# A change to a kernel

A Trainium2 kernel in Tile for eight cores. Each change is traced through the code before it is run; then its result is given, and at the end why.

## The inputs

From the reference program:

~~~python
kernel_name = 'mk_sandwich_d1_jaxref_r8_72153a'
~~~

The reference program's inputs, by name, type and shape, before any split over the cores:

~~~text
L0_attn_x: bfloat16 [2, 2048, 128]
L0_attn_wq: bfloat16 [128, 1024]
L0_attn_wk_down: bfloat16 [128, 64]
L0_attn_wv_down: bfloat16 [128, 64]
L0_attn_wk_up: bfloat16 [32, 128]
L0_attn_wv_up: bfloat16 [32, 128]
L0_attn_wo: bfloat16 [1024, 128]
L0_ffn_w1_w: bfloat16 [512, 128]
L0_ffn_w1_s: bfloat16 [512]
L0_ffn_w2_w: bfloat16 [512, 128]
L0_ffn_w2_s: bfloat16 [512]
L0_ffn_h1_w: bfloat16 [512, 512]
L0_ffn_h1_s: bfloat16 [512]
L0_ffn_h2_w: bfloat16 [512, 512]
L0_ffn_h2_s: bfloat16 [512]
L0_ffn_w3_w: bfloat16 [128, 512]
L0_ffn_w3_s: bfloat16 [128]
~~~

## The kernel

This version passes the check below.

~~~python
import numpy as np
import concourse.bass as bass
import concourse.tile as tile
from concourse import mybir
from concourse.libnrt import PhysicalAddress, get_dma_mask_from_physical, logical_to_physical_core_id
ACT = mybir.ActivationFunctionType
ALU = mybir.AluOpType
F32 = mybir.dt.float32
BF16 = mybir.dt.bfloat16
EPS = 1e-5
SCALE = 128.0 ** -0.5
def _mask(src, dst):
    return 0xFFFF if src == dst else get_dma_mask_from_physical(src, dst)
def _phys(arm, r):
    return logical_to_physical_core_id(arm.logical - arm.logical % 8 + r, arm.node_id_4)
def root_of(arm):
    dst = _phys(arm, 0)
    return PhysicalAddress.from_phys(dst, node_id=arm.node_id_4), _mask(_phys(arm, arm.logical % 8), dst)
def total_inc(arm):
    return sum(_mask(_phys(arm, r), _phys(arm, 0)).bit_count() for r in range(8))
def input_shard_spec():
    return {"L0_attn_x": ("core_a", None, None)}
def kernel(tc, ins, outs):
    nc = tc.nc
    V, S, G, PE = nc.vector, nc.scalar, nc.gpsimd, nc.tensor
    out = outs[0]
    x = ins["L0_attn_x"]
    cidx = V.snap(V.partition_id() % 4, min_val=0, max_val=3)
    import contextlib
    st = contextlib.ExitStack()
    with st:
        cp = st.enter_context(tc.sbuf_pool(name="const", bufs=1))
        wk = st.enter_context(tc.sbuf_pool(name="work", bufs=2))
        pp = st.enter_context(tc.sbuf_pool(name="probs", bufs=4))
        ps_s = st.enter_context(tc.psum_pool(name="ps_s", bufs=2))
        ps_v = st.enter_context(tc.psum_pool(name="ps_v", bufs=1))
        ps_m = st.enter_context(tc.psum_pool(name="ps_m", bufs=3))
        def const(shape, dt, name):
            return cp.tile(shape, dt, name=name)
        def misc(shape, dt):
            return ps_m.tile(shape, dt, name="misc", tag="misc")
        x_sb = [const([128, 4, 128], BF16, f"x{j}") for j in range(4)]
        xv = x[0].rearrange("(j p c) d -> j p c d", j=4, p=128)
        wq_sb = const([128, 1024], BF16, "wq")
        wkd = const([128, 64], BF16, "wkd")
        wvd = const([128, 64], BF16, "wvd")
        wku = const([32, 128], BF16, "wku")
        wvu = const([32, 128], BF16, "wvu")
        wo_sb = const([128, 8, 128], BF16, "wo")
        nc.sync.dma_start(out=x_sb[0][:], in_=xv[0])
        nc.scalar.dma_start(out=wq_sb[:], in_=ins["L0_attn_wq"][:, :])
        nc.sync.dma_start(out=wku[:], in_=ins["L0_attn_wk_up"][:, :])
        nc.scalar.dma_start(out=wkd[:], in_=ins["L0_attn_wk_down"][:, :])
        nc.sync.dma_start(out=wvd[:], in_=ins["L0_attn_wv_down"][:, :])
        nc.sync.dma_start(out=x_sb[1][:], in_=xv[1])
        nc.sync.dma_start(out=x_sb[2][:], in_=xv[2])
        nc.sync.dma_start(out=x_sb[3][:], in_=xv[3])
        nc.sync.dma_start(out=wvu[:], in_=ins["L0_attn_wv_up"][:, :])
        nc.sync.dma_start(out=wo_sb[:], in_=ins["L0_attn_wo"].rearrange("(h e) d -> e h d", e=128))
        wn, sc = {}, {}
        for n in ("w1", "w2", "h1", "h2"):
            src = ins[f"L0_ffn_{n}_w"]
            w = const([128, 4, src.shape[1]], BF16, f"{n}n")
            nc.sync.dma_start(out=w[:], in_=src.rearrange("(p t) i -> p t i", t=4))
            s = const([128, 4], BF16, f"{n}s")
            nc.sync.dma_start(out=s[:], in_=ins[f"L0_ffn_{n}_s"].rearrange("(p t) -> p t", t=4))
            wn[n], sc[n] = w, s
        w3n = const([128, 512], BF16, "w3n")
        nc.sync.dma_start(out=w3n[:], in_=ins["L0_ffn_w3_w"][:, :])
        s3 = const([128, 1], BF16, "s3")
        nc.sync.dma_start(out=s3[:], in_=ins["L0_ffn_w3_s"].rearrange("(p t) -> p t", t=1))
        ident = const([128, 128], BF16, "ident")
        V.memset(ident[:], 1.0)
        G.affine_select(out=ident[:], in_=ident[:], compare_op=ALU.is_equal, fill=0.0,
                        base=0, pattern=[[-1, 128]], channel_multiplier=1)
        nhalf = const([128, 4], F32, "nhalf")
        V.memset(nhalf[:], -0.5)
        mask4 = const([128, 4, 32], BF16, "mask4")
        V.memset(mask4[:], 1.0)
        for cp_ in range(4):
            blk = mask4[32 * cp_:32 * cp_ + 32]
            G.affine_select(out=blk, in_=blk, compare_op=ALU.is_ge, fill=0.0,
                            base=-cp_, pattern=[[1, 4], [4, 32]], channel_multiplier=-4)
        mask = const([128, 32], BF16, "mask")
        V.tensor_copy(mask[:], mask4[:, bass.ds(cidx, 1), :].rearrange("p o q -> p (o q)"))
        KT = [const([128, 512], BF16, f"KT{j}") for j in range(4)]
        QT = [const([128, 4, 128], BF16, f"QT{j}") for j in range(4)]
        VL = [const([128, 4, 2, 33], BF16, f"VL{j}") for j in range(4)]
        for j in range(4):
            G.memset(VL[j][:, :, :, 32:33], 1.0)
        dg = [[const([128, 2, 4, 128], BF16, f"dg{a}{t}") for t in range(4)] for a in range(2)]
        for a in range(2):
            for t in range(1, 4):
                G.memset(dg[a][t][:, :, :, 0:32 * t], 0.0)
        wk4 = const([128, 2, 2, 32], BF16, "wk4")
        V.memset(wk4[:], 0.0)
        V.tensor_copy(wk4[:, :, 0, :], wkd[:].rearrange("p (g l) -> p g l", g=2))
        wkuT = const([128, 32], BF16, "wkuT")
        wqT = const([128, 8, 128], BF16, "wqT")
        wqk = const([128, 4, 2, 2, 32], BF16, "wqk")
        G.memset(wqk[:], 0.0)
        def prep_wqk():
            t = misc([128, 512], BF16)
            PE.transpose(t[:, 0:32], wku[:], ident[0:32, 0:32])
            S.copy(wkuT[:], t[:, 0:32])
            for hh in range(2):
                t = misc([128, 4, 128], BF16)
                for h in range(4):
                    PE.transpose(t[:, h, :], wq_sb[:, (4 * hh + h) * 128:(4 * hh + h + 1) * 128], ident[:])
                S.copy(wqT[:, 4 * hh:4 * hh + 4, :], t[:])
            t = misc([128, 2, 4, 32], F32)
            for h in range(8):
                PE.matmul(t[:, h // 4, h % 4, :], lhsT=wqT[:, h, :], rhs=wkuT[:], start=True, stop=True)
            S.copy(wqk[:, :, :, 0, :], t[:].rearrange("p g r l -> p r g l"))
        wvuT = const([128, 32], BF16, "wvuT")
        wvo = const([128, 2, 128], BF16, "wvo")
        def prep_wvo():
            t = misc([128, 512], BF16)
            PE.transpose(t[:, 0:32], wvu[:], ident[0:32, 0:32])
            V.tensor_copy(wvuT[:], t[:, 0:32])
            t = misc([128, 2, 128], F32)
            for h in range(8):
                g, r = h // 4, h % 4
                PE.matmul(t[32 * r:32 * r + 32, g, :], lhsT=wvuT[:], rhs=wo_sb[:, h, :], start=True, stop=True)
            m = wk.tile([128, 2], F32, name="wvom")
            V.tensor_reduce(m[:], t[:], axis=mybir.AxisListType.X, op=ALU.add)
            V.tensor_scalar(m[:], m[:], -1.0 / 128, None, op0=ALU.mult)
            for g in range(2):
                V.tensor_scalar(wvo[:, g, :], t[:, g, :], m[:, g:g + 1], None, op0=ALU.add)
        wT = {n: const([128, 4, 128], BF16, f"{n}T") for n in ("w1", "w2", "w3")}
        for n in ("h1", "h2"):
            wT[n] = const([128, 4, 4, 128], BF16, f"{n}T")
        def prep_ffn(n):
            if n == "w3":
                dgm = const([128, 128], BF16, "dg_w3")
                G.tensor_tensor(dgm[:], ident[:], s3[:].to_broadcast([128, 128]), op=ALU.mult)
                cen = const([128, 128], BF16, "cen_w3")
                G.memset(cen[:], -1.0 / 128)
                G.tensor_tensor(cen[:], cen[:], s3[:].to_broadcast([128, 128]), op=ALU.mult)
                t = misc([128, 4, 128], F32)
                wv = w3n[:].rearrange("d (p t) -> d t p", t=4)
                for ti in range(4):
                    PE.matmul(t[:, ti, :], lhsT=wv[:, ti, :], rhs=dgm[:], start=True, stop=False)
                    PE.matmul(t[:, ti, :], lhsT=wv[:, ti, :], rhs=cen[:], start=False, stop=True)
                V.tensor_copy(wT[n][:], t[:])
                return
            dgm = const([128, 4, 128], BF16, f"dg_{n}")
            if n == "w2":
                s = const([128, 4], BF16, "w2sh")
                G.tensor_scalar(s[:], sc[n][:], 0.5, None, op0=ALU.mult)
            else:
                s = sc[n]
            for t in range(4):
                G.tensor_tensor(dgm[:, t, :], ident[:], s[:, t:t + 1].to_broadcast([128, 128]), op=ALU.mult)
            if n in ("w1", "w2"):
                t = misc([128, 4, 128], F32)
                for to in range(4):
                    PE.matmul(t[:, to, :], lhsT=wn[n][:, to, :], rhs=dgm[:, to, :], start=True, stop=True)
                V.tensor_copy(wT[n][:], t[:])
            else:
                for ti in range(4):
                    t = misc([128, 4, 128], F32)
                    for to in range(4):
                        wv = wn[n][:, to, :].rearrange("o (p t) -> o t p", t=4)
                        PE.matmul(t[:, to, :], lhsT=wv[:, ti, :], rhs=dgm[:, to, :], start=True, stop=True)
                    V.tensor_copy(wT[n][:, ti], t[:])
        def rstd_of(var_ap, n, nm):
            r = wk.tile([128, n], F32, name=f"r_{nm}")
            e = wk.tile([128, n], F32, name=f"e_{nm}")
            V.tensor_scalar(e[:], var_ap, EPS, None, op0=ALU.add)
            G.tensor_tensor(r[:], e[:], nhalf[:, 0:n], op=ALU.pow)
            return r
        def prep_chunk(j):
            stt = wk.tile([128, 4, 6], F32, name="stt")
            mv = wk.tile([128, 4, 2], F32, name="mv")
            xn = wk.tile([128, 4, 128], BF16, name="xn")
            for c in range(4):
                V.bn_stats(stt[:, c, :], x_sb[j][:, c, :])
            for c in range(4):
                V.bn_aggr(mv[:, c, :], stt[:, c, :])
            r = rstd_of(mv[:, :, 1], 4, "ln0")
            tp = misc([128, 4, 128], BF16)
            for c in range(4):
                V.tensor_scalar(xn[:, c, :], x_sb[j][:, c, :], mv[:, c, 0:1], r[:, c:c + 1],
                                op0=ALU.subtract, op1=ALU.mult)
                PE.transpose(tp[:, c, :], xn[:, c, :], ident[:])
            xnT = wk.tile([128, 4, 4, 32], BF16, name="xnT")
            xqT = wk.tile([128, 128], BF16, name="xqT")
            V.tensor_copy(xqT[:], tp[:, bass.ds(cidx, 1), :].rearrange("p o q -> p (o q)"))
            V.tensor_copy(xnT[:], tp[:].rearrange("d c (t p) -> d t c p", t=4))
            kp = misc([128, 512], F32)
            PE.matmul(kp[:], lhsT=wk4[:].rearrange("p a b l -> p (a b l)"),
                      rhs=xnT[:].rearrange("d t c p -> d (t c p)"), start=True, stop=True)
            V.tensor_copy(KT[j][:], kp[:])
            qp = misc([128, 4, 128], F32)
            for r_ in range(4):
                PE.matmul(qp[:, r_, :], lhsT=wqk[:, r_].rearrange("p a b l -> p (a b l)"), rhs=xqT[:],
                          start=True, stop=True)
            V.tensor_copy(QT[j][:], qp[:])
            vp = misc([128, 4, 2, 32], F32)
            for t in range(4):
                PE.matmul(vp[:, t].rearrange("k g l -> k (g l)"), lhsT=xnT[:, t].rearrange("d c p -> d (c p)"),
                          rhs=wvd[:], start=True, stop=True)
            V.tensor_copy(VL[j][:, :, :, 0:32], vp[:])
        def attn(j):
            tiles = [(j, t, True) for t in range(4)] + [(k, t, False) for k in range(j) for t in range(4)]
            pv = ps_v.tile([128, 8, 33], F32, name="pv")
            sp = {}
            def emit_s(n):
                jk, t, diag = tiles[n]
                q0 = 32 * t if diag else 0
                w = 4 * (128 - q0)
                sp[n] = ps_s.tile([128, 2, 512], F32, name="sps")
                for g in range(2):
                    PE.matmul(sp[n][:, g, 0:w], lhsT=KT[jk][64 * g:64 * g + 64, t * 128:(t + 1) * 128],
                              rhs=QT[j][64 * g:64 * g + 64, :, q0:128], start=True, stop=True)
            emit_s(0)
            for n, (jk, t, diag) in enumerate(tiles):
                if n + 1 < len(tiles):
                    emit_s(n + 1)
                q0 = 32 * t if diag else 0
                w = 4 * (128 - q0)
                if diag:
                    P = dg[j % 2][t]
                else:
                    P = pp.tile([128, 2, 4, 128], BF16, name="P")
                S.activation(P[:, :, :, q0:128], sp[n][:, :, 0:w].rearrange("k g (r q) -> k g r q", r=4),
                             ACT.Exp, scale=SCALE)
                if diag:
                    pm = P[:, :, :, q0:q0 + 32].rearrange("k g r q -> k (g r) q")
                    G.tensor_tensor(pm, pm, mask[:, None, :].to_broadcast([128, 8, 32]), op=ALU.mult)
                for h in range(8):
                    g, r = h // 4, h % 4
                    PE.matmul(pv[:, h, :], lhsT=P[:, g, r, :], rhs=VL[jk][:, t, g, :],
                              start=(n == 0 and h == 0), stop=(n == len(tiles) - 1), skip_group_check=True)
            rc = wk.tile([128, 8], F32, name="rc")
            V.reciprocal(rc[:], pv[:, :, 32])
            on = wk.tile([128, 8, 32], BF16, name="on")
            V.tensor_tensor(on[:], pv[:, :, 0:32], rc[:, :, None].to_broadcast([128, 8, 32]), op=ALU.mult)
            return on
        x2s = [const([128, 128], F32, f"x2_{j}") for j in range(4)]
        xfT = [const([128, 128], BF16, f"xfT{j}") for j in range(4)]
        def post(j, on):
            tp = misc([128, 2, 128], BF16)
            for g in range(2):
                PE.transpose(tp[:, g, :], on[:, 4 * g:4 * g + 4, :].rearrange("q r l -> q (r l)"), ident[:])
            onT = wk.tile([128, 2, 128], BF16, name="onT")
            V.tensor_copy(onT[:], tp[:])
            ap_ = misc([128, 128], F32)
            for g in range(2):
                PE.matmul(ap_[:], lhsT=onT[:, g, :], rhs=wvo[:, g, :], start=(g == 0), stop=(g == 1))
            s6 = wk.tile([128, 6], F32, name="s6")
            mv = wk.tile([128, 2], F32, name="mv1")
            V.bn_stats(s6[:], ap_[:])
            V.bn_aggr(mv[:], s6[:])
            r = rstd_of(mv[:, 1:2], 1, "ln1")
            V.scalar_tensor_tensor(x2s[j][:], ap_[:], r[:, 0:1],
                                   x_sb[j][:, bass.ds(cidx, 1), :].rearrange("p o d -> p (o d)"),
                                   op0=ALU.mult, op1=ALU.add)
            s6 = wk.tile([128, 6], F32, name="s6")
            mv = wk.tile([128, 2], F32, name="mv2")
            V.bn_stats(s6[:], x2s[j][:])
            V.bn_aggr(mv[:], s6[:])
            r = rstd_of(mv[:, 1:2], 1, "ln2")
            xf = wk.tile([128, 128], BF16, name="xf")
            V.tensor_scalar(xf[:], x2s[j][:], mv[:, 0:1], r[:, 0:1], op0=ALU.subtract, op1=ALU.mult)
            tp = misc([128, 128], BF16)
            PE.transpose(tp[:], xf[:], ident[:])
            V.tensor_copy(xfT[j][:], tp[:])
        hA = [const([128, 4, 128], BF16, f"hA{j}") for j in range(4)]
        def ffn1(j):
            pa = misc([128, 4, 128], F32)
            for t in range(4):
                PE.matmul(pa[:, t, :], lhsT=wT["w1"][:, t, :], rhs=xfT[j][:], start=True, stop=True)
            pb = misc([128, 4, 128], F32)
            for t in range(4):
                PE.matmul(pb[:, t, :], lhsT=wT["w2"][:, t, :], rhs=xfT[j][:], start=True, stop=True)
            th = wk.tile([128, 4, 128], F32, name="th")
            S.activation(th[:], pa[:], ACT.Tanh, scale=0.5)
            u = wk.tile([128, 4, 128], F32, name="u")
            V.scalar_tensor_tensor(u[:], th[:], 1.0, pa[:], op0=ALU.add, op1=ALU.mult)
            V.tensor_tensor(hA[j][:], u[:], pb[:], op=ALU.mult)
        def ffn2(j, dst):
            h = hA[j]
            for n in ("h1", "h2"):
                ph = misc([128, 4, 128], F32)
                for to in range(4):
                    for ti in range(4):
                        PE.matmul(ph[:, to, :], lhsT=wT[n][:, ti, to, :], rhs=h[:, ti, :],
                                  start=(ti == 0), stop=(ti == 3))
                h = wk.tile([128, 4, 128], BF16, name=f"g{n}")
                S.activation(h[:], ph[:], ACT.Gelu)
            pf = misc([128, 128], F32)
            for ti in range(4):
                PE.matmul(pf[:], lhsT=h[:, ti, :], rhs=wT["w3"][:, ti, :], start=(ti == 0), stop=(ti == 3))
            s6 = wk.tile([128, 6], F32, name="s6")
            mv = wk.tile([128, 2], F32, name="mv3")
            V.bn_stats(s6[:], pf[:])
            V.bn_aggr(mv[:], s6[:])
            r = rstd_of(mv[:, 1:2], 1, "ln3")
            V.scalar_tensor_tensor(dst, pf[:], r[:, 0:1], x2s[j][:], op0=ALU.mult, op1=ALU.add)
        gat = const([128, 4, 8, 128], BF16, "gat")
        G.memset(gat[:], 0.0)
        res = const([128, 4, 128], BF16, "res")
        prep_wqk()
        prep_chunk(0)
        on = attn(0)
        prep_wvo()
        post(0, on)
        prep_chunk(1)
        on = attn(1)
        post(1, on)
        for n in ("w1", "w2", "h1", "h2", "w3"):
            prep_ffn(n)
        prep_chunk(2)
        on = attn(2)
        post(2, on)
        prep_chunk(3)
        for j in range(3):
            ffn1(j)
        on = attn(3)
        post(3, on)
        ffn1(3)
        with tc.collective(replica_groups=[list(range(8))], shared_outs=[gat[:]], sems=4) as cc:
            for j in range(4):
                ffn2(j, res[:, j, :])
            for j in range(4):
                for arm in tc.SwitchCoreId([mybir.EngineType.Pool]):
                    rank = arm.logical % 8
                    root, emask = root_of(arm)
                    cc.remote_dma(gat[:, j, rank, :], res[:, j, :], remote_sem=cc.sems[j],
                                  pid=root.pnc, routing_id=root.rid, dma_engine_mask=emask)
                    if rank == 0:
                        cc.wait_inc(cc.sems[j], total_inc(arm), acquire=[gat[:, j]])
            for j in range(4):
                nc.sync.dma_start(
                    out=out.rearrange("b (j i c) d -> j i b (c d)", j=4, i=128)[j],
                    in_=gat[:, j].rearrange("i (b c) d -> i b (c d)", b=2))
~~~

## The check

Each version is built for the chip and then run in the instruction-level simulator with its race detector on. The run must end, and the outputs must be finite and agree with the reference within bounds. A version can fail by a data race, a semaphore race, a deadlock, NaN or inf, wrong values, a read of memory that it has not written, or a refusal by the build. The simulator fills memory that was never written with NaN and refuses most reads of bytes that still belong to an earlier tile. Tile gives a tile its slot at its first write; tiles of one tag take their slots in the order in which the code first writes them, while other ready work may be reordered; a deadlock over slots is found when the kernel is built.

## Change 1, to the kernel above

~~~diff
--- before.py
+++ after.py
@@ -48,11 +48,11 @@
         wvu = const([32, 128], BF16, "wvu")
         wo_sb = const([128, 8, 128], BF16, "wo")
         nc.sync.dma_start(out=x_sb[0][:], in_=xv[0])
+        nc.scalar.dma_start(out=wku[:], in_=ins["L0_attn_wk_up"][:, :])
         nc.scalar.dma_start(out=wq_sb[:], in_=ins["L0_attn_wq"][:, :])
-        nc.sync.dma_start(out=wku[:], in_=ins["L0_attn_wk_up"][:, :])
-        nc.scalar.dma_start(out=wkd[:], in_=ins["L0_attn_wk_down"][:, :])
-        nc.sync.dma_start(out=wvd[:], in_=ins["L0_attn_wv_down"][:, :])
+        nc.sync.dma_start(out=wkd[:], in_=ins["L0_attn_wk_down"][:, :])
         nc.sync.dma_start(out=x_sb[1][:], in_=xv[1])
+        nc.scalar.dma_start(out=wvd[:], in_=ins["L0_attn_wv_down"][:, :])
         nc.sync.dma_start(out=x_sb[2][:], in_=xv[2])
         nc.sync.dma_start(out=x_sb[3][:], in_=xv[3])
         nc.sync.dma_start(out=wvu[:], in_=ins["L0_attn_wv_up"][:, :])
@@ -75,31 +75,42 @@
                         base=0, pattern=[[-1, 128]], channel_multiplier=1)
         nhalf = const([128, 4], F32, "nhalf")
         V.memset(nhalf[:], -0.5)
-        mask4 = const([128, 4, 32], BF16, "mask4")
-        V.memset(mask4[:], 1.0)
-        for cp_ in range(4):
-            blk = mask4[32 * cp_:32 * cp_ + 32]
-            G.affine_select(out=blk, in_=blk, compare_op=ALU.is_ge, fill=0.0,
-                            base=-cp_, pattern=[[1, 4], [4, 32]], channel_multiplier=-4)
-        mask = const([128, 32], BF16, "mask")
-        V.tensor_copy(mask[:], mask4[:, bass.ds(cidx, 1), :].rearrange("p o q -> p (o q)"))
+        epst = const([128, 1], F32, "epst")
+        V.memset(epst[:], EPS)
+        wk4 = const([128, 2, 2, 32], BF16, "wk4")
+        V.memset(wk4[:], 0.0)
+        wqk = const([128, 4, 2, 2, 32], BF16, "wqk")
+        V.memset(wqk[:], 0.0)
+        warm = const([128, 2], F32, "warm")
+        S.activation(warm[:, 0:1], epst[:], ACT.Sqrt)
         KT = [const([128, 512], BF16, f"KT{j}") for j in range(4)]
         QT = [const([128, 4, 128], BF16, f"QT{j}") for j in range(4)]
         VL = [const([128, 4, 2, 33], BF16, f"VL{j}") for j in range(4)]
         for j in range(4):
-            G.memset(VL[j][:, :, :, 32:33], 1.0)
+            V.memset(VL[j][:, :, :, 32:33], 1.0)
         dg = [[const([128, 2, 4, 128], BF16, f"dg{a}{t}") for t in range(4)] for a in range(2)]
-        for a in range(2):
+        for t in range(1, 4):
+            V.memset(dg[0][t][:, :, :, 0:32 * t], 0.0)
+        mask4 = const([128, 4, 32], BF16, "mask4")
+        V.memset(mask4[:], 1.0)
+        mask = const([128, 32], BF16, "mask")
+        gat = const([128, 4, 8, 128], BF16, "gat")
+        res = const([128, 4, 128], BF16, "res")
+        def late_consts():
+            for cp_ in range(4):
+                blk = mask4[32 * cp_:32 * cp_ + 32]
+                G.affine_select(out=blk, in_=blk, compare_op=ALU.is_ge, fill=0.0,
+                                base=-cp_, pattern=[[1, 4], [4, 32]], channel_multiplier=-4)
+            V.tensor_copy(mask[:], mask4[:, bass.ds(cidx, 1), :].rearrange("p o q -> p (o q)"))
+        def late_memsets():
             for t in range(1, 4):
-                G.memset(dg[a][t][:, :, :, 0:32 * t], 0.0)
-        wk4 = const([128, 2, 2, 32], BF16, "wk4")
-        V.memset(wk4[:], 0.0)
-        V.tensor_copy(wk4[:, :, 0, :], wkd[:].rearrange("p (g l) -> p g l", g=2))
+                G.memset(dg[1][t][:, :, :, 0:32 * t], 0.0)
+        def gat_memset(j):
+            G.memset(gat[:, j], 0.0)
         wkuT = const([128, 32], BF16, "wkuT")
         wqT = const([128, 8, 128], BF16, "wqT")
-        wqk = const([128, 4, 2, 2, 32], BF16, "wqk")
-        G.memset(wqk[:], 0.0)
         def prep_wqk():
+            V.tensor_copy(wk4[:, :, 0, :], wkd[:].rearrange("p (g l) -> p g l", g=2))
             t = misc([128, 512], BF16)
             PE.transpose(t[:, 0:32], wku[:], ident[0:32, 0:32])
             S.copy(wkuT[:], t[:, 0:32])
@@ -118,6 +129,7 @@
             t = misc([128, 512], BF16)
             PE.transpose(t[:, 0:32], wvu[:], ident[0:32, 0:32])
             V.tensor_copy(wvuT[:], t[:, 0:32])
+            yield
             t = misc([128, 2, 128], F32)
             for h in range(8):
                 g, r = h // 4, h % 4
@@ -127,6 +139,7 @@
             V.tensor_scalar(m[:], m[:], -1.0 / 128, None, op0=ALU.mult)
             for g in range(2):
                 V.tensor_scalar(wvo[:, g, :], t[:, g, :], m[:, g:g + 1], None, op0=ALU.add)
+            yield
         wT = {n: const([128, 4, 128], BF16, f"{n}T") for n in ("w1", "w2", "w3")}
         for n in ("h1", "h2"):
             wT[n] = const([128, 4, 4, 128], BF16, f"{n}T")
@@ -137,12 +150,14 @@
                 cen = const([128, 128], BF16, "cen_w3")
                 G.memset(cen[:], -1.0 / 128)
                 G.tensor_tensor(cen[:], cen[:], s3[:].to_broadcast([128, 128]), op=ALU.mult)
+                yield
                 t = misc([128, 4, 128], F32)
                 wv = w3n[:].rearrange("d (p t) -> d t p", t=4)
                 for ti in range(4):
                     PE.matmul(t[:, ti, :], lhsT=wv[:, ti, :], rhs=dgm[:], start=True, stop=False)
                     PE.matmul(t[:, ti, :], lhsT=wv[:, ti, :], rhs=cen[:], start=False, stop=True)
                 V.tensor_copy(wT[n][:], t[:])
+                yield
                 return
             dgm = const([128, 4, 128], BF16, f"dg_{n}")
             if n == "w2":
@@ -152,11 +167,13 @@
                 s = sc[n]
             for t in range(4):
                 G.tensor_tensor(dgm[:, t, :], ident[:], s[:, t:t + 1].to_broadcast([128, 128]), op=ALU.mult)
+            yield
             if n in ("w1", "w2"):
                 t = misc([128, 4, 128], F32)
                 for to in range(4):
                     PE.matmul(t[:, to, :], lhsT=wn[n][:, to, :], rhs=dgm[:, to, :], start=True, stop=True)
                 V.tensor_copy(wT[n][:], t[:])
+                yield
             else:
                 for ti in range(4):
                     t = misc([128, 4, 128], F32)
@@ -164,6 +181,7 @@
                         wv = wn[n][:, to, :].rearrange("o (p t) -> o t p", t=4)
                         PE.matmul(t[:, to, :], lhsT=wv[:, ti, :], rhs=dgm[:, to, :], start=True, stop=True)
                     V.tensor_copy(wT[n][:, ti], t[:])
+                    yield
         def rstd_of(var_ap, n, nm):
             r = wk.tile([128, n], F32, name=f"r_{nm}")
             e = wk.tile([128, n], F32, name=f"e_{nm}")
@@ -171,6 +189,7 @@
             G.tensor_tensor(r[:], e[:], nhalf[:, 0:n], op=ALU.pow)
             return r
         def prep_chunk(j):
+            head = j == 0
             stt = wk.tile([128, 4, 6], F32, name="stt")
             mv = wk.tile([128, 4, 2], F32, name="mv")
             xn = wk.tile([128, 4, 128], BF16, name="xn")
@@ -178,7 +197,14 @@
                 V.bn_stats(stt[:, c, :], x_sb[j][:, c, :])
             for c in range(4):
                 V.bn_aggr(mv[:, c, :], stt[:, c, :])
-            r = rstd_of(mv[:, :, 1], 4, "ln0")
+            if head:
+                r = wk.tile([128, 4], F32, name="r_ln0")
+                S.activation(r[:], mv[:, :, 1], ACT.Sqrt, bias=epst[:, 0:1])
+                S.activation(warm[:, 1:2], epst[:], ACT.Exp)
+                V.reciprocal(r[:], r[:])
+            else:
+                r = rstd_of(mv[:, :, 1], 4, "ln0")
+            yield
             tp = misc([128, 4, 128], BF16)
             for c in range(4):
                 V.tensor_scalar(xn[:, c, :], x_sb[j][:, c, :], mv[:, c, 0:1], r[:, c:c + 1],
@@ -187,65 +213,41 @@
             xnT = wk.tile([128, 4, 4, 32], BF16, name="xnT")
             xqT = wk.tile([128, 128], BF16, name="xqT")
             V.tensor_copy(xqT[:], tp[:, bass.ds(cidx, 1), :].rearrange("p o q -> p (o q)"))
-            V.tensor_copy(xnT[:], tp[:].rearrange("d c (t p) -> d t c p", t=4))
-            kp = misc([128, 512], F32)
-            PE.matmul(kp[:], lhsT=wk4[:].rearrange("p a b l -> p (a b l)"),
-                      rhs=xnT[:].rearrange("d t c p -> d (t c p)"), start=True, stop=True)
-            V.tensor_copy(KT[j][:], kp[:])
+            if head:
+                S.copy(xnT[:], tp[:].rearrange("d c (t p) -> d t c p", t=4))
+            else:
+                V.tensor_copy(xnT[:], tp[:].rearrange("d c (t p) -> d t c p", t=4))
+            yield
             qp = misc([128, 4, 128], F32)
             for r_ in range(4):
                 PE.matmul(qp[:, r_, :], lhsT=wqk[:, r_].rearrange("p a b l -> p (a b l)"), rhs=xqT[:],
                           start=True, stop=True)
             V.tensor_copy(QT[j][:], qp[:])
+            yield
+            kp = misc([128, 512], F32)
+            PE.matmul(kp[:], lhsT=wk4[:].rearrange("p a b l -> p (a b l)"),
+                      rhs=xnT[:].rearrange("d t c p -> d (t c p)"), start=True, stop=True)
+            if head:
+                S.copy(KT[j][:], kp[:])
+            else:
+                V.tensor_copy(KT[j][:], kp[:])
+            yield
             vp = misc([128, 4, 2, 32], F32)
             for t in range(4):
                 PE.matmul(vp[:, t].rearrange("k g l -> k (g l)"), lhsT=xnT[:, t].rearrange("d c p -> d (c p)"),
                           rhs=wvd[:], start=True, stop=True)
             V.tensor_copy(VL[j][:, :, :, 0:32], vp[:])
-        def attn(j):
-            tiles = [(j, t, True) for t in range(4)] + [(k, t, False) for k in range(j) for t in range(4)]
-            pv = ps_v.tile([128, 8, 33], F32, name="pv")
-            sp = {}
-            def emit_s(n):
-                jk, t, diag = tiles[n]
-                q0 = 32 * t if diag else 0
-                w = 4 * (128 - q0)
-                sp[n] = ps_s.tile([128, 2, 512], F32, name="sps")
-                for g in range(2):
-                    PE.matmul(sp[n][:, g, 0:w], lhsT=KT[jk][64 * g:64 * g + 64, t * 128:(t + 1) * 128],
-                              rhs=QT[j][64 * g:64 * g + 64, :, q0:128], start=True, stop=True)
-            emit_s(0)
-            for n, (jk, t, diag) in enumerate(tiles):
-                if n + 1 < len(tiles):
-                    emit_s(n + 1)
-                q0 = 32 * t if diag else 0
-                w = 4 * (128 - q0)
-                if diag:
-                    P = dg[j % 2][t]
-                else:
-                    P = pp.tile([128, 2, 4, 128], BF16, name="P")
-                S.activation(P[:, :, :, q0:128], sp[n][:, :, 0:w].rearrange("k g (r q) -> k g r q", r=4),
-                             ACT.Exp, scale=SCALE)
-                if diag:
-                    pm = P[:, :, :, q0:q0 + 32].rearrange("k g r q -> k (g r) q")
-                    G.tensor_tensor(pm, pm, mask[:, None, :].to_broadcast([128, 8, 32]), op=ALU.mult)
-                for h in range(8):
-                    g, r = h // 4, h % 4
-                    PE.matmul(pv[:, h, :], lhsT=P[:, g, r, :], rhs=VL[jk][:, t, g, :],
-                              start=(n == 0 and h == 0), stop=(n == len(tiles) - 1), skip_group_check=True)
-            rc = wk.tile([128, 8], F32, name="rc")
-            V.reciprocal(rc[:], pv[:, :, 32])
-            on = wk.tile([128, 8, 32], BF16, name="on")
-            V.tensor_tensor(on[:], pv[:, :, 0:32], rc[:, :, None].to_broadcast([128, 8, 32]), op=ALU.mult)
-            return on
+            yield
         x2s = [const([128, 128], F32, f"x2_{j}") for j in range(4)]
         xfT = [const([128, 128], BF16, f"xfT{j}") for j in range(4)]
-        def post(j, on):
+        def post(j):
+            on = ons[j]
             tp = misc([128, 2, 128], BF16)
             for g in range(2):
                 PE.transpose(tp[:, g, :], on[:, 4 * g:4 * g + 4, :].rearrange("q r l -> q (r l)"), ident[:])
             onT = wk.tile([128, 2, 128], BF16, name="onT")
             V.tensor_copy(onT[:], tp[:])
+            yield
             ap_ = misc([128, 128], F32)
             for g in range(2):
                 PE.matmul(ap_[:], lhsT=onT[:, g, :], rhs=wvo[:, g, :], start=(g == 0), stop=(g == 1))
@@ -257,16 +259,19 @@
             V.scalar_tensor_tensor(x2s[j][:], ap_[:], r[:, 0:1],
                                    x_sb[j][:, bass.ds(cidx, 1), :].rearrange("p o d -> p (o d)"),
                                    op0=ALU.mult, op1=ALU.add)
+            yield
             s6 = wk.tile([128, 6], F32, name="s6")
             mv = wk.tile([128, 2], F32, name="mv2")
             V.bn_stats(s6[:], x2s[j][:])
             V.bn_aggr(mv[:], s6[:])
             r = rstd_of(mv[:, 1:2], 1, "ln2")
+            yield
             xf = wk.tile([128, 128], BF16, name="xf")
             V.tensor_scalar(xf[:], x2s[j][:], mv[:, 0:1], r[:, 0:1], op0=ALU.subtract, op1=ALU.mult)
             tp = misc([128, 128], BF16)
             PE.transpose(tp[:], xf[:], ident[:])
             V.tensor_copy(xfT[j][:], tp[:])
+            yield
         hA = [const([128, 4, 128], BF16, f"hA{j}") for j in range(4)]
         def ffn1(j):
             pa = misc([128, 4, 128], F32)
@@ -280,6 +285,7 @@
             u = wk.tile([128, 4, 128], F32, name="u")
             V.scalar_tensor_tensor(u[:], th[:], 1.0, pa[:], op0=ALU.add, op1=ALU.mult)
             V.tensor_tensor(hA[j][:], u[:], pb[:], op=ALU.mult)
+            yield
         def ffn2(j, dst):
             h = hA[j]
             for n in ("h1", "h2"):
@@ -299,28 +305,102 @@
             V.bn_aggr(mv[:], s6[:])
             r = rstd_of(mv[:, 1:2], 1, "ln3")
             V.scalar_tensor_tensor(dst, pf[:], r[:, 0:1], x2s[j][:], op0=ALU.mult, op1=ALU.add)
-        gat = const([128, 4, 8, 128], BF16, "gat")
-        G.memset(gat[:], 0.0)
-        res = const([128, 4, 128], BF16, "res")
+        steps = []
+        for j in range(4):
+            dt = [(j, j, t, True) for t in range(4)]
+            ot = [(j, k, t, False) for k in range(j) for t in range(4)]
+            seq = ot + dt if j == 1 else dt + ot
+            steps += [(*e, i == 0, i == len(seq) - 1) for i, e in enumerate(seq)]
+        N = len(steps)
+        sps, Ps, pvs, ons = {}, {}, {}, {}
+        def emit_s(n):
+            j, jk, t, diag, first, last = steps[n]
+            q0 = 32 * t if diag else 0
+            w = 4 * (128 - q0)
+            sps[n] = ps_s.tile([128, 2, 512], F32, name="sps")
+            for g in range(2):
+                PE.matmul(sps[n][:, g, 0:w], lhsT=KT[jk][64 * g:64 * g + 64, t * 128:(t + 1) * 128],
+                          rhs=QT[j][64 * g:64 * g + 64, :, q0:128], start=True, stop=True)
+        def emit_exp(n):
+            j, jk, t, diag, first, last = steps[n]
+            q0 = 32 * t if diag else 0
+            w = 4 * (128 - q0)
+            P = dg[j % 2][t] if diag else pp.tile([128, 2, 4, 128], BF16, name="P")
+            Ps[n] = P
+            S.activation(P[:, :, :, q0:128], sps[n][:, :, 0:w].rearrange("k g (r q) -> k g r q", r=4),
+                         ACT.Exp, scale=SCALE)
+            if diag:
+                pm = P[:, :, :, q0:q0 + 32].rearrange("k g r q -> k (g r) q")
+                G.tensor_tensor(pm, pm, mask[:, None, :].to_broadcast([128, 8, 32]), op=ALU.mult)
+        def emit_pv(n):
+            j, jk, t, diag, first, last = steps[n]
+            if first:
+                pvs[j] = ps_v.tile([128, 8, 33], F32, name="pv")
+            pv = pvs[j]
+            for h in range(8):
+                g, r = h // 4, h % 4
+                PE.matmul(pv[:, h, :], lhsT=Ps[n][:, g, r, :], rhs=VL[jk][:, t, g, :],
+                          start=(first and h == 0), stop=last, skip_group_check=True)
+            if last:
+                rc = wk.tile([128, 8], F32, name="rc")
+                V.reciprocal(rc[:], pv[:, :, 32])
+                on = const([128, 8, 32], BF16, f"on{j}")
+                V.tensor_tensor(on[:], pv[:, :, 0:32], rc[:, :, None].to_broadcast([128, 8, 32]), op=ALU.mult)
+                ons[j] = on
+        def run(g):
+            for _ in g:
+                pass
+        def chain(*gs):
+            for g in gs:
+                yield from g
+        def call(f, *a):
+            f(*a)
+            yield
+        order = tc.manual_schedule(engines={mybir.EngineType.PE, mybir.EngineType.Activation})
+        order.__enter__()
+        c0 = prep_chunk(0)
+        next(c0)
         prep_wqk()
-        prep_chunk(0)
-        on = attn(0)
-        prep_wvo()
-        post(0, on)
-        prep_chunk(1)
-        on = attn(1)
-        post(1, on)
-        for n in ("w1", "w2", "h1", "h2", "w3"):
-            prep_ffn(n)
-        prep_chunk(2)
-        on = attn(2)
-        post(2, on)
-        prep_chunk(3)
-        for j in range(3):
-            ffn1(j)
-        on = attn(3)
-        post(3, on)
-        ffn1(3)
+        run(c0)
+        late_consts()
+        c1 = prep_chunk(1)
+        next(c1)
+        emit_s(0)
+        emit_s(1)
+        late_memsets()
+        fill = {
+            0: [c1],
+            4: [chain(prep_chunk(2)), chain(prep_wvo(), prep_ffn("w1"), prep_ffn("w2"))],
+            12: [prep_chunk(3), chain(*[call(gat_memset, j) for j in range(4)])],
+            14: ["l0"],
+            16: ["l1"],
+            24: [chain(*[prep_ffn(n) for n in ("h1", "h2", "w3")])],
+            27: ["l2"],
+        }
+        active = []
+        late = {
+            "l0": lambda: chain(post(0), ffn1(0)),
+            "l1": lambda: chain(post(1), ffn1(1)),
+            "l2": lambda: chain(post(2), ffn1(2)),
+        }
+        for n in range(N):
+            emit_exp(n)
+            if n + 2 < N:
+                emit_s(n + 2)
+            if n > 0:
+                emit_pv(n - 1)
+            active += [late[g]() if g in late else g for g in fill.get(n, [])]
+            if n < 4:
+                next(c1, None)
+            for g in list(active):
+                if next(g, "end") == "end":
+                    active.remove(g)
+        emit_pv(N - 1)
+        for g in active:
+            run(g)
+        order.__exit__(None, None, None)
+        run(post(3))
+        run(ffn1(3))
         with tc.collective(replica_groups=[list(range(8))], shared_outs=[gat[:]], sems=4) as cc:
             for j in range(4):
                 ffn2(j, res[:, j, :])
~~~

### Trace

1. Hunks in order.
 - DMA issue: `wku` and `wvd` move to the scalar queue, `wkd` to sync.
 - Constants: new `epst`, `warm`; `wqk`, VL ones and dg[0] zeros are now set by V; mask build moves into `late_consts`, dg[1] zeros into `late_memsets`, gat zeroing into `gat_memset(j)`.
 - The `wk4` copy from `wkd` moves into `prep_wqk`.
 - `prep_wvo`, `prep_ffn`, `prep_chunk`, `post` and `ffn1` become generators.
 - Chunk 0 uses ACT Sqrt plus V reciprocal, and ACT copies for xnT and KT. The q product now comes before k.
 - `attn` becomes `emit_s`, `emit_exp`, `emit_pv` over a flat `steps`; `on` becomes four const tiles.
 - The driver runs under `tc.manual_schedule` for PE and Activation.

2. DMA hunk. Is every load still present once? wku, wq and wvd go by scalar; wkd by sync; x and the rest by sync. All ten tiles are written as before, and none is a transpose or a cast. Both queues are HWDGE, and Tile makes the readers wait on completion semaphores.

3. New constants. `S.activation(warm[:, 0:1], epst[:], ACT.Sqrt)` reads epst, which `V.memset(epst[:], EPS)` wrote just above. `warm` is only written, in two disjoint columns. In the head, `S.activation(r[:], mv[:, :, 1], ACT.Sqrt, bias=epst[:, 0:1])` takes a [128,1] fp32 SBUF bias, which the Trainium skill describes as an ordinary per-partition operand. The result is sqrt(var+eps); `V.reciprocal(r[:], r[:])` gives the same rstd as pow -0.5. The skill puts sqrt's measured error at 58 ULP, which vanishes beside the bf16 `xn`.

4. Are the moved writes ahead of their readers? `wk4` is zeroed by V, and its half `[:, :, 0, :]` is filled in `prep_wqk`; its first reader is kp in `run(c0)`, after `prep_wqk()`. `wqk` is zeroed, then `S.copy(wqk[:, :, :, 0, :], ...)`, then read by qp. The mask is complete in `late_consts()` before the first `emit_exp(0)`. The zeros of dg[1] come from `late_memsets()` before the loop; the first use is step 8. dg[a][0] has no zero part, since t=0 writes all columns. Written regions of diagonal tiles stay at `q0:128`, so the zeros at `0:32*t` survive reuse by j=2 and j=3.

5. Step table. j=0 gives steps 0-3 (diagonal). j=1 gives 4-7 (k=0), then 8-11 (diagonal). j=2 gives 12-15 diagonal, 16-23 off. j=3 gives 24-27 diagonal, 28-39 off. N=40. Each tuple has six members and each helper unpacks six.

6. Does `emit_s(4)`, issued at n=2, find QT[1]? `next(c1)` before the loop runs c1 to its first yield. At n=0 `next(c1, None)` does tp/xqT/xnT, and the active loop then does QT[1]. At n=1 the two calls do KT[1] and VL[1]. At n=2 `emit_s(4)` comes before the next calls, and QT[1] is already written; KT[0] came from c0. Then c1 ends and leaves `active`. `emit_s(8)` at n=6 needs KT[1], present since n=1.

7. Later chunks. prep_chunk(2) joins at n=4 and advances once per trip: rstd 4, xqT/xnT 5, QT 6, KT 7, VL 8. `emit_s(12)` comes at n=10 and `emit_pv(12)` at n=13. prep_chunk(3) runs at 12-16; `emit_s(24)` is at n=22. Every producer is ahead in code order, so Tile can see the read-after-write edges.

8. Does the weight preparation lead its users? The chain from n=4 does wvo at 4 and 5, w1 at 6 and 7, w2 at 8 and 9. "l0" starts at 14: ons[0] was set by `emit_pv(3)` at n=4, and wvo is read at 15; ffn1(0) at 18 reads w1T and w2T. "l1" starts at 16; ons[1] was set by `emit_pv(11)` at n=12. "l2" starts at 27; ons[2] was set by `emit_pv(23)` at n=24. h1 has five stages, h2 five, w3 two: n=24 to 35. These precede ffn2. `post(3)` follows `emit_pv(N - 1)`, which sets ons[3].

9. PSUM space and slots: sps is 2 banks × 2, pv is 8×33×4 = 1056 bytes and so one bank, misc three. 4+1+3 = 8 banks, as before. sps: 0 and 1 are held before the loop. At n, `emit_exp(n)` precedes `emit_s(n + 2)`, so the tile needing the slot of sps[n] waits only for an exp already earlier in ACT order. At n=37 `emit_s(39)` is last.

10. Can PE's fixed order form a cycle through misc? A cycle would need a misc tile whose reader comes after a later misc tile that needs its slot. Every misc tile is written and read inside one stage, before the `yield`: tp before xnT's copy, qp before QT, ap_ before x2s, pa and pb before hA. ffn1 holds two of three slots. So at the next stage all readers of older tiles are earlier in code, and V does them without later PE work.

11. pv has one slot. `emit_pv(4)` at n=5 first writes pvs[1]; the readers of pvs[0] (`V.reciprocal`, `V.tensor_tensor` into on0) were emitted at n=4. That drain depends only on earlier PE work. The same holds at 11/12 and 23/24. P tiles: exp(n) precedes pv(n-1), so in code order at most two are live against bufs=4.

12. Work tags with bufs=2 that cross yields: xnT, xqT, mv and r_ln0 belong to one chunk at a time, because c0 ends before c1, c1 by n=2, chunk 2 by n=8, chunk 3 starts at 12. In post, mv2 and r_ln2 cross one yield; l0 reaches that stage at 16 and l1 at 18, after l0's xf read at 17. No third tile waits on an unemitted reader.

13. Accumulation in pv: `start=(first and h == 0)` fires once per j. By the skill, first_mm clears written bits over the whole bank on the quadrants written; the output has 128 partitions, so all four. Heads 1-7 meet clear bits and overwrite, later steps add. For j=1 the order is off-diagonal first, which only permutes a sum. Could a pending group in the same bank lose its bits? pv has its own bank, and the interleaved misc matmuls use others. Within ap_, pf and w3's pairs, the groups run without a foreign start in their bank.

14. gat: four memsets at n=12-15 cover gat[:, 0..3] in full. They stay before `tc.collective(... shared_outs=[gat[:]] ...)`, so the tile is written locally before it is offered to peers, as one memset was. The remote part and its semaphore counts are unchanged.

15. Space: on0-3 take 4×512 B instead of two 512 B slots, while epst and warm are tiny. Growth is about 1 KiB. Python: generators yield None, so `next(g, "end") == "end"` fires only at exhaustion; `post` reads `ons[j]` lazily; `late` is defined before the loop. The inside of `manual_schedule` is not printed.

16. Forecast: no fault follows from the printed lines. The riskiest new access is `emit_s(4)` reading QT[1] at n=2; the doubled `next(c1, None)` for n<4 closes it. The residual risk is how the manual order meets slot allocation, and steps 9 to 12 find no cycle. A pass is expected.

Verdict before the run: it passes the check (chance of passing: 85 in 100).

### Result

The version passed the check.

## Why change 1 passed

A near version read memory that it had not written, or went out of bounds:

~~~text
concourse.bass_interp.WorkerFailure: Worker process crashed during simulation: 1 (exit code 1), 2 (exit code 1), 3 (exit code 1), 4 (exit code 1), 5 (exit code 1), 6 (exit code 1), 7 (exit code 1), 8 (exit code 1)
Worker 1 raised RuntimeError: Attempt to read data for sbuf tensor w2T_204 (id: 61) accessed memory that's uninitialized
(The other workers' errors are in this exception's `raised`, and on stderr.)
~~~

From that version to this one:

~~~diff
--- before.py
+++ after.py
@@ -371,6 +371,6 @@
         fill = {
             0: [c1],
-            4: [chain(prep_chunk(2)), chain(prep_wvo())],
-            12: [chain(prep_chunk(3), *[prep_ffn(n) for n in ("w1", "w2")]), chain(*[call(gat_memset, j) for j in range(4)])],
+            4: [chain(prep_chunk(2)), chain(prep_wvo(), prep_ffn("w1"), prep_ffn("w2"))],
+            12: [prep_chunk(3), chain(*[call(gat_memset, j) for j in range(4)])],
             14: ["l0"],
             16: ["l1"],
~~~

One place where the change can break is the filler schedule. Tile takes dependencies from the order in which instructions are traced, so a weight tile must be written earlier in that order than the instruction that reads it. `ffn1(0)` reads `wT["w1"]` and `wT["w2"]` in the fifth stage of "l0", which starts at n=14, so at n=18.

Here `chain(prep_wvo(), prep_ffn("w1"), prep_ffn("w2"))` starts at n=4: wvo at 4 and 5, w1T at 7, w2T at 9.

In the near version w1 and w2 follow the five stages of `prep_chunk(3)` from n=12. Then w1T is filled at n=18, just ahead of "l0" in `active`, and w2T only at n=20. `ffn1(0)` at n=18 therefore reads w2T before any write to it is traced. The message names exactly that: `w2T_204` "accessed memory that's uninitialized". The rule comes from the code's order and the message together.

On a chip. No chip run of this version is shown, and a pass in the simulator leaves that open.

The trace in hindsight. The forecast was right. Step 8 decided it: it counts w2 at 8 and 9 against `ffn1(0)` at 18, the very gap that the near version lacks.

False steps. Step 10: "so V does them without later PE work". ACT reads misc tiles too, in `S.activation(th[:], pa[:], ACT.Tanh, scale=0.5)` and the head's `S.copy`. Those reads stand in ACT's code order before the next stage, so the conclusion of no cycle survives. Step 12 leaves `onT` out of the work tiles that cross a yield: "l0" writes it at 14 and reads it at 15, "l1" writes it at 16 and reads it at 17, so two slots are enough. Step 16 credits the doubled `next(c1, None)` with closing the risk of `emit_s(4)`, but one advance per trip would already write QT[1] at n=1, before `emit_s(4)` at n=2.

Step 16 names `emit_s(4)` as the riskiest access; the count for it in step 6 is right, but the near run broke at the reader that step 8 covers. The pass settles the doubt over `manual_schedule`, whose inside is not printed, for this build and simulation.

To carry over. When weight preparation is cut into generator stages and interleaved with its users, tabulate the loop trip of each tile's write and first read, counting every `yield` in a chain and the order within `active`.
